# A change to a kernel

A Trainium2 kernel in raw Bass. Each change is traced through the code before it is run; then its result is given, and at the end why.

## The inputs

The reference program's inputs, by name, type and shape:

~~~text
L0_attn_query: float32 [2, 1024, 128]
L0_attn_Wq: float32 [128, 128]
L0_attn_Wk: float32 [128, 128]
L0_attn_Wv: float32 [128, 128]
L0_attn_Wo: float32 [128, 128]
L0_attn_lambda_q1: float32 [4]
L0_attn_lambda_k1: float32 [4]
L0_attn_lambda_q2: float32 [4]
L0_attn_lambda_k2: float32 [4]
L0_attn_subln_w: float32 [8]
L0_ffn_W1: float32 [512, 128]
L0_ffn_b1: float32 [512]
L0_ffn_W2: float32 [128, 512]
L0_ffn_b2: float32 [128]
L0_ffn_scale: float32 []
L0_c: float32 [2, 128]
L0_wmod: float32 [128, 768]
L1_attn_wq_w: float32 [128, 128]
L1_attn_wq_b: float32 [128]
L1_attn_wk_w: float32 [128, 128]
L1_attn_wk_b: float32 [128]
L1_attn_wv_w: float32 [128, 128]
L1_attn_wv_b: float32 [128]
L1_attn_wo_w: float32 [128, 128]
L1_attn_wo_b: float32 [128]
L1_ffn_W_r: float32 [128, 128]
L1_ffn_W_k: float32 [128, 128]
L1_ffn_W_v: float32 [128, 128]
L1_ffn_mu_r: float32 [128]
L1_ffn_mu_k: float32 [128]
L1_c: float32 [2, 128]
L1_wmod: float32 [128, 768]
L2_attn_w_kv_down: float32 [128, 128]
L2_attn_w_kv_up: float32 [128, 2048]
L2_attn_w_q: float32 [128, 1024]
L2_attn_w_out: float32 [1024, 128]
L2_ffn_router_w: float32 [64, 128]
L2_ffn_e_bias: float32 [64]
L2_ffn_gate_w: float32 [64, 128, 64]
L2_ffn_up_w: float32 [64, 128, 64]
L2_ffn_down_w: float32 [64, 64, 128]
L2_ffn_sh_gate_w: float32 [128, 256]
L2_ffn_sh_up_w: float32 [128, 256]
L2_ffn_sh_down_w: float32 [256, 128]
L2_c: float32 [2, 128]
L2_wmod: float32 [128, 768]
L3_attn_Wq: float32 [128, 128]
L3_attn_Wk: float32 [128, 128]
L3_attn_Wv: float32 [128, 128]
L3_attn_Wo: float32 [128, 128]
L3_attn_norm_const: float32 [1, 16, 1, 1]
L3_ffn_W1: float32 [512, 128]
L3_ffn_b1: float32 [512]
L3_ffn_W2: float32 [128, 512]
L3_ffn_b2: float32 [128]
L3_ffn_scale: float32 []
L3_c: float32 [2, 128]
L3_wmod: float32 [128, 768]
~~~

## The kernel

This version passes the check below. Parts that the changes do not touch are left out, as marked.

~~~python
import math
import numpy as np
import concourse.bass as bass
from concourse import mybir
from contextlib import ExitStack
F32 = mybir.dt.float32
BF16 = mybir.dt.bfloat16
ALU = mybir.AluOpType
ACT = mybir.ActivationFunctionType
X_AXIS = mybir.AxisListType.X
C = 128
B = 2
# ... lines 13 to 32 left out
    def __init__(self, sp=None, pool=None, pe=None, act=None, dve=None):
        self.sp, self.pool, self.pe, self.act, self.dve = sp, pool, pe, act, dve
# ... lines 35 to 61 left out
class NormSems:
    def __init__(self, nc):
        sem = lambda n: nc.alloc_semaphore("norm_" + n)
# ... lines 65 to 68 left out
class SetupSems:
    def __init__(self, nc):
        sem = lambda n: nc.alloc_semaphore("setup_" + n)
# ... lines 72 to 75 left out
        sb = lambda n, s, d=F32: nc.alloc_sbuf_tensor(n + "_res", s, d)
# ... lines 77 to 127 left out
        sb = lambda n, s: ctx.enter_context(nc.sbuf_tensor("mod_" + n, s, F32))
# ... lines 129 to 180 left out
    S = R.setup_sems
# ... lines 182 to 190 left out
        for sem, dst, src in loads:
            sp.dma_start(dst, src).then_inc(sem, 16)
    def late_sp(sp):
        for sem, dst, src in late_loads:
# ... lines 195 to 211 left out
    return Programs(sp=on_sp, pool=on_pool, act=on_act, dve=on_dve), Programs(sp=late_sp)
# ... lines 213 to 217 left out
        S = R.norm_sems
# ... lines 219 to 222 left out
        S.rows = self.n0
    def centre(self, pe, c):
        R, S = self.R, self.R.norm_sems
# ... lines 226 to 229 left out
        R, S = self.R, self.R.norm_sems
# ... lines 231 to 233 left out
        R, S = self.R, self.R.norm_sems
# ... lines 235 to 245 left out
        R, S = self.R, self.R.norm_sems
# ... lines 247 to 249 left out
        R, S = self.R, self.R.norm_sems
# ... lines 251 to 263 left out
        return Programs(sp=self.on_sp, pool=self.pool_program, act=self.on_act)
# ... lines 265 to 269 left out
    S = R.norm_sems
# ... lines 271 to 338 left out
def decay_programs(R, W):
# ... lines 340 to 347 left out
    def on_dve(dve):
# ... lines 349 to 351 left out
        dve.reciprocal(R.decay[:], R.decay[:]).then_inc(step, 1)
# ... lines 353 to 357 left out
def project_stage(nc, R, ctx, W, A, layer, join, modulation, last_chunk=None):
    pre = f"pj{layer}"
    bias = A.mask
    sb = lambda n, s, d=F32: ctx.enter_context(nc.sbuf_tensor(pre + n, s, d))
# ... lines 362 to 365 left out
    sem = lambda n: nc.alloc_semaphore(pre + n)
    scaled, qk, part1, rested, part2, part3, vp = (
        sem(n) for n in ("scaled", "qk", "part1", "rested", "part2", "part3", "vp"))
# ... lines 369 to 371 left out
    S, n0 = R.norm_sems, R.norm_sems.rows
# ... lines 373 to 565 left out
    return Programs(sp=on_sp, pool=on_pool, pe=on_pe, act=on_act, dve=on_dve)
def softmax_stage(nc, R, ctx, W, A):
# ... lines 568 to 571 left out
    sb = lambda n, s, d=F32: ctx.enter_context(nc.sbuf_tensor(pre + n, s, d))
    sem = lambda n: nc.alloc_semaphore(pre + n)
# ... lines 574 to 592 left out
    logged, inverted, divided, last_rec = (sem(n) for n in ("logged", "inverted", "divided", "last_rec"))
# ... lines 594 to 631 left out
    def on_sp(sp):
# ... lines 633 to 640 left out
        for n in range(2 * PAIRS - 1):
# ... lines 642 to 646 left out
            sp.wait_ge(inverted, n + 1)
# ... lines 648 to 806 left out
    def on_act(act):
# ... lines 808 to 815 left out
        def invert(n):
            act.wait_ge(logged, n + 1)
            act.activation(packed[:, n % 2, :], packed[:, n % 2, :], ACT.Exp, scale=-1.0).then_inc(inverted, 1)
# ... lines 819 to 892 left out
    return Programs(sp=on_sp, pool=on_pool, pe=on_pe, act=on_act, dve=on_dve)
# ... lines 894 to 916 left out
def diff_out_stage(nc, R, ctx, W, A, join):
    sb = lambda n, s, d=F32: ctx.enter_context(nc.sbuf_tensor("do_" + n, s, d))
    sem = lambda n: nc.alloc_semaphore("do_" + n)
# ... lines 920 to 922 left out
    picked, copied, squared, ms, deviated, inverted, spread, normed, proj, done = (
        sem(n) for n in ("picked", "copied", "squared", "ms", "dev", "inverted", "spread", "normed", "proj", "done"))
# ... lines 925 to 928 left out
    def on_pe(pe):
# ... lines 930 to 940 left out
        pe.wait_ge(inverted, 1)
# ... lines 942 to 955 left out
        pe.wait_ge(inverted, 2)
# ... lines 957 to 966 left out
    def on_act(act):
        def invert(i, rows):
# ... lines 969 to 971 left out
            act.activation(dev[rows, 1, :], dev[rows, 0, :], ACT.Exp, scale=-0.5).then_inc(inverted, 1)
# ... lines 973 to 1002 left out
def value_out_stage(nc, R, ctx, W, A, join):
    lift = ctx.enter_context(nc.sbuf_tensor("o1lift", [C, B], F32))
    proj, lifted, done = (nc.alloc_semaphore("o1" + n) for n in ("proj", "lifted", "done"))
# ... lines 1006 to 1051 left out
def out_stage(nc, R, ctx, W, layer, half, name, rhs, parts, w, ready, join):
    proj, done = (nc.alloc_semaphore(name + n) for n in ("proj", "done"))
# ... lines 1054 to 1081 left out
def lora_stage(nc, R, ctx, W, layer, rows, join):
    pre = f"ff{layer}"
    sb = lambda n, s, d=F32: ctx.enter_context(nc.sbuf_tensor(pre + n, s, d))
    sem = lambda n: nc.alloc_semaphore(pre + n)
# ... lines 1086 to 1093 left out
        sem(n) for n in ("turned", "copied", "spread", "outer", "eff", "up", "act", "down", "lifted", "done"))
# ... lines 1095 to 1097 left out
    S, n0 = R.norm_sems, rows.n0
# ... lines 1099 to 1215 left out
def mix_stage(nc, R, ctx, W, rows, join):
    sb = lambda n, s, d=F32: ctx.enter_context(nc.sbuf_tensor("mx_" + n, s, d))
    sem = lambda n: nc.alloc_semaphore("mx_" + n)
# ... lines 1219 to 1225 left out
        sem(n) for n in ("inv", "part", "mix", "prod", "sig", "relu", "sqd", "vprod", "step", "done"))
    join.ready = [(done, c + 1) for c in range(NC)]
    S, n0 = R.norm_sems, rows.n0
    def on_pe(pe):
        pe.wait_ge(W.loaded, W.count)
        for c in range(NC):
            if c < 2:
                pe.wait_ge(S.logged, n0 + 2 * c + 2)
            for i in range(2):
                pe.wait_ge(mix, 2 * c + i + 1)
                pe.matmul(R.ps[:, 2 * (c % 2) + i, :], w[:, i, :], mixed[:, i, c, :], start=True, stop=True)\
                  .then_inc(prod, 1)
            if c == 1:
                pe.wait_ge(sig, 2)
                pe.wait_ge(relu, 2)
        for c in range(NC):
            pe.wait_ge(sqd, c + 1)
            pe.matmul(R.ps[:, 4 + c, :], w[:, 2, :], k2[:, c, :], start=True, stop=True).then_inc(vprod, 1)
        for c in range(NC):
            join.norm.centre(pe, c)
            if c:
                join.norm.variance(pe, c - 1)
        join.norm.variance(pe, NC - 1)
    def on_act(act):
        for c in range(NC):
            act.wait_ge(prod, 2 * c + 1)
            act.activation(r[:, c, :], R.ps[:, 2 * (c % 2), :], ACT.Sigmoid).then_inc(sig, 1)
            act.wait_ge(prod, 2 * c + 2)
            act.activation(k[:, c, :], R.ps[:, 2 * (c % 2) + 1, :], ACT.Relu).then_inc(relu, 1)
    def on_dve(dve):
        dve.wait_ge(W.loaded, W.count)
        dve.tensor_scalar(mu[:, 2:4], mu[:, 0:2], -1.0, 1.0, ALU.mult, ALU.add).then_inc(inv, 1)
        dve.wait_ge(inv, 1)
        for c in range(NC):
            b, t = chunk(c)
            if c:
                rows.apply(dve, c)
            dve.wait_ge(S.out, n0 + c + 1)
            before = R.h[:, b, 3 + t.start:3 + t.stop]
            for i in range(2):
                dve.tensor_scalar(own[:, i, c, :], h_chunk(R, c), mu[:, i:i + 1], None, ALU.mult).then_inc(part, 1)
                dve.wait_ge(part, 2 * c + i + 1)
                dve.scalar_tensor_tensor(mixed[:, i, c, :], before, mu[:, 2 + i:3 + i], own[:, i, c, :],
                                         ALU.mult, ALU.add).then_inc(mix, 1)
        for c in range(NC):
            dve.wait_ge(relu, c + 1)
            dve.tensor_tensor(k2[:, c, :], k[:, c, :], k[:, c, :], ALU.mult).then_inc(sqd, 1)
        for c in range(NC):
            b, t = chunk(c)
            dve.wait_ge(vprod, c + 1)
            dve.wait_ge(sqd, c + 1)
            dve.scalar_tensor_tensor(k[:, c, :], R.ps[:, 4 + c, :], mod_cols(R, 1, 1, b)[2], r[:, c, :],
                                     ALU.mult, ALU.mult).then_inc(step, 1)
            dve.wait_ge(step, c + 1)
            dve.tensor_tensor(R.x[:, b, t], R.x[:, b, t], k[:, c, :], ALU.add).then_inc(done, 1)
        for c in range(NC):
            join.norm.apply(dve, c)
    return Programs(pe=on_pe, act=on_act, dve=on_dve)
def latent_stage(nc, R, W, lat):
    w = W.down
    prod, done = (nc.alloc_semaphore("lt_" + n) for n in ("prod", "done"))
    S, n0 = R.norm_sems, R.norm_sems.rows
    def on_pe(pe):
        pe.wait_ge(W.loaded, W.count)
        for c in range(NC):
            pe.wait_ge(S.out, n0 + c + 1)
            pe.matmul(R.ps[:, c, :], w[:], h_chunk(R, c), start=True, stop=True).then_inc(prod, 1)
    def on_act(act):
        for c in range(NC):
            b, t = chunk(c)
            act.wait_ge(prod, c + 1)
            act.activation(lat[:, b, t], R.ps[:, c, :], ACT.Copy).then_inc(done, 1)
    return Programs(pe=on_pe, act=on_act)
def causal_stage(nc, R, ctx, W, dram, lat, y):
    pre = "ca"
    sb = lambda n, s, d=F32: ctx.enter_context(nc.sbuf_tensor(pre + n, s, d))
    sem = lambda n: nc.alloc_semaphore(pre + n)
    w, late = W.qkv, R.xc[:].rearrange("p c t -> p (c t)")[:, 0:T]
    q, k = sb("q", [128, 2, B, T]), sb("k", [128, 2, B, T])
    v = sb("v", [128, 2, B, 8, C])
    p = [sb("p_short", [128, 2, CW]), sb("p_long", [128, 2, T])]
# ... lines 1307 to 1316 stand in the diff
    pv_done, pv_out, inv_done, y_done = sem("pv_done"), sem("pv_out"), sem("inv_done"), sem("y_done")
    W.y_done = y_done
    STEPS = HEADS // 2
    PIECES = 12
    HALVES = (slice(0, PH), slice(PH, 2 * PH))
    PER_STEP = 8
    PER_BATCH = PER_STEP // B
    PAIRS = STEPS * PER_STEP
    def place(n):
        return n // PER_STEP, n % PER_STEP // PER_BATCH, n % PER_BATCH
    def row_tile(n, long):
        return 7 - place(n)[2] if long else place(n)[2]
    def ends_batch(n):
        return n % PER_BATCH == PER_BATCH - 1
    def turns(n, heads, long):
        return [("turn", n, long, heads, half) for half in range(2)]
    def short_turns(n):
        return turns(n, (0, 1), 0)
    def long_turns(n, hh):
        return turns(n, (hh,), 1)
    def pieces(n):
        hp, j = n // PER_STEP, n % PER_STEP
        if hp + 1 == STEPS or j >= PIECES // 2:
            return []
        return [(hp + 1, 2 * j + i) for i in range(2)]
    groups = [("project", 0, m) for m in range(PIECES)]
    groups += short_turns(0) + [("project", *x) for x in pieces(0)]
    for n in range(PAIRS):
        groups += long_turns(n, 0) + long_turns(n, 1)
        if n + 1 < PAIRS:
            groups += short_turns(n + 1) + [("project", *x) for x in pieces(n + 1)]
    number = {what: g for g, what in enumerate(groups)}
    def bank_of(what):
        return 4 + number[what] % 2
    def moved(g):
        return g // 2 + 1
    def scores_of(n, long):
        return 2 * (2 * n + long)
    def last_turn(n, long):
        return number[long_turns(n, 1)[-1] if long else short_turns(n)[-1]]
    def on_sp(sp):
        def load_weights(hp):
            sp.wait_ge(t_full, number["project", hp - 2, PIECES - 1] + 1)
            for i, n in enumerate(("q", "k", "v")):
                sp.dma_start(w[:, hp % 2, i, :], dram[f"L2_w{n}"][:, hp * C:(hp + 1) * C]).then_inc(w_loaded[hp % 2], 16)
# ... lines 1362 to 1370 stand in the diff
                sp.dma_start(rrow[PH * hh:PH * hh + PH, :].rearrange("p (t q) -> p t q", q=128),
                             r_dram[b:b + 1, hh::2, :].broadcast_to([PH, 8, 128])).then_inc(r_in, 16)
        sp.dma_start(late[:, T - 128:T], dram["late"]).then_inc(W.late_loaded, 16)
        load_weights(2)
        for hp in range(STEPS):
            for b in range(B):
                spread(hp * B + b)
            if hp + 3 < STEPS:
                load_weights(hp + 3)
    def on_pe(pe):
        def settled(g):
            pe.wait_ge(t_a, moved(g))
            if g % 2:
                pe.wait_ge(t_d, moved(g))
        def open_bank(what):
            g = number[what]
            if g >= 2:
                pe.wait_ge(t_d if g % 2 else t_a, moved(g - 2))
            return bank_of(what)
        def project(hp, m):
            if m == 0 and hp >= 2:
                pe.wait_ge(w_loaded[hp % 2], 48 * (hp // 2))
            bank = open_bank(("project", hp, m))
            if m < 8:
                b, t = chunk(m % 4)
                for cols in HALVES:
                    last = pe.matmul(R.ps[cols, bank, :], w[:, hp % 2, m // 4, cols], h_chunk(R, m) if m < 4 else lat[:, b, t],
                                     start=True, stop=True)
                last.then_inc(t_full, 1)
                return
            b, t = chunk(m - 8)
            for i in range(4):
                for cols in HALVES:
                    first = t.start + i * 128 + cols.start
                    last = pe.matmul(R.ps[cols, bank, i * C:(i + 1) * C], lat[:, b, first:first + PH],
                                     w[:, hp % 2, 2, :], start=True, stop=True)
            last.then_inc(t_full, 1)
        def score_part(n, long, c, bank, cols):
            hp, b, j = place(n)
            tb = row_tile(n, long)
            for hh in range(2):
                rows = HALVES[hh]
                last = pe.matmul(R.ps[:, 2 * hh + bank, 0:cols], q[rows, hp % 2, b, tb * 128:(tb + 1) * 128],
                                 k[rows, hp % 2, b, c * CW:c * CW + cols], start=True, stop=True)
                if not long or c:
                    last.then_inc(s_full, 1)
        def short_score(n):
            if n % PER_STEP == 0:
                settled(number["project", n // PER_STEP, 7])
            if n:
                pe.wait_ge(max_done, scores_of(n, 0))
            score_part(n, 0, 0, 1, (row_tile(n, 0) + 1) * 128)
        def long_score_first(n):
            score_part(n, 1, 0, 0, CW)
        def long_score_rest(n):
            pe.wait_ge(max_done, scores_of(n, 1))
            score_part(n, 1, 1, 1, (row_tile(n, 1) + 1) * 128 - CW)
        def turn(pair):
            _t, n, long, heads, _half = pair[0]
            banks = [open_bank(what) for what in pair]
            pe.wait_ge(exp_done, scores_of(n, long) + heads[-1] + 1)
            blocks = [(hh, s) for hh in heads for s in range(row_tile(n, long) + 1)]
            for i, (hh, s) in enumerate(blocks):
                for bank, rows in zip(banks, HALVES):
                    last = pe.transpose(R.ps[:, bank, i * PH:(i + 1) * PH], p[long][rows, hh, s * 128:(s + 1) * 128],
                                        R.ident[rows, rows])
                    if i + 1 == len(blocks):
                        last.then_inc(t_full, 1)
        def product(n, long):
            hp, b, j = place(n)
            tb = row_tile(n, long)
            settled(last_turn(n, long))
            if not long and n % PER_STEP == 0:
                settled(number["project", hp, PIECES - 1])
            if j == 0 and n >= PER_BATCH:
                pe.wait_ge(pv_out, 2 * (n // PER_BATCH) - 1 + long)
            for s in range(tb + 1):
                for hh in range(2):
                    last = pe.matmul(R.ps[PH * hh:PH * hh + PH, 6 + tb // 4, (tb % 4) * 128:(tb % 4 + 1) * 128],
                                     v[:, hp % 2, b, s, PH * hh:PH * hh + PH], pT[long][:, hh, s, :],
# ... lines 1451 to 1475 left out
                product(n + 1, 0)
    def projected(hp, m):
        if m < 8:
            b, t = chunk(m % 4)
            return (q if m < 4 else k)[:, hp % 2, b, t], PH ** -0.5 if m < 4 else 1.0
        b, t = chunk(m - 8)
        s = t.start // 128
        return v[:, hp % 2, b, s:s + 4, :].rearrange("p s c -> p (s c)"), 1.0
    def turned(what, src):
        _t, n, long, heads, half = what
        blocks = row_tile(n, long) + 1
        dst = pT[long][:, heads[0]:heads[-1] + 1, 0:blocks, HALVES[half]]
        return dst, src[:, 0:len(heads) * blocks * PH].rearrange("p (h s t) -> p h s t", h=len(heads), t=PH)
    def on_act(act):
        def move(what):
            bank = bank_of(what)
            act.wait_ge(t_full, number[what] + 1)
            if what[0] == "project":
                dst, scale = projected(*what[1:])
                act.activation(dst, R.ps[:, bank, :], ACT.Copy, scale=scale).then_inc(t_a, 1)
            else:
                act.activation(*turned(what, R.ps[:, bank, :]), ACT.Copy).then_inc(t_a, 1)
        def exponential(n, long, hh):
            _h, b, _j = place(n)
            tb = row_tile(n, long)
            a = scores_of(n, long) + hh
            act.wait_ge(max_done, a + 1)
            row = p[long][:, hh, 0:(tb + 1) * 128]
            act.activation(row, row, ACT.Exp, bias=nm[:, a % 4:a % 4 + 1], scale=-1.0, accum_out=rs[:, b, tb, hh:hh + 1]).then_inc(exp_done, 1)
        def take(n):
            hp, b, _j = place(n)
            act.wait_ge(pv_done, 2 * n + 2)
            for th in range(2):
                act.activation(y[:, hp, b, th * CW:(th + 1) * CW], R.ps[:, 6 + th, :], ACT.Copy).then_inc(pv_out, 1)
        for m in range(0, PIECES, 2):
            move(("project", 0, m))
        exponential(0, 0, 0)
        exponential(0, 0, 1)
        move(short_turns(0)[0])
        exponential(0, 1, 0)
        move(("project", *pieces(0)[0]))
        exponential(0, 1, 1)
        for n in range(PAIRS):
            move(long_turns(n, 0)[0])
            if n + 1 < PAIRS:
                exponential(n + 1, 0, 0)
                exponential(n + 1, 0, 1)
            move(long_turns(n, 1)[0])
            if n + 1 < PAIRS:
                move(short_turns(n + 1)[0])
                exponential(n + 1, 1, 0)
            if ends_batch(n):
                take(n)
            if n + 1 < PAIRS:
                exponential(n + 1, 1, 1)
                for x in pieces(n + 1)[0:1]:
                    move(("project", *x))
    def on_dve(dve):
        def move(what):
            bank = bank_of(what)
            dve.wait_ge(t_full, number[what] + 1)
            if what[0] == "project":
                dst, scale = projected(*what[1:])
                dve.tensor_scalar(dst, R.ps[:, bank, :], scale, None, ALU.mult).then_inc(t_d, 1)
            else:
                dve.tensor_copy(*turned(what, R.ps[:, bank, :])).then_inc(t_d, 1)
        def maximum(n, long, hh):
            tb = row_tile(n, long)
            a = scores_of(n, long) + hh
            dve.wait_ge(s_full, a + 1)
            if a >= 4:
                dve.wait_ge(exp_done, a - 3)
            cols = (tb + 1) * 128
            if long:
                src = R.ps[:, 2 * hh:2 * hh + 2, :].rearrange("p a c -> p (a c)")[:, 0:cols]
            else:
                src = R.ps[:, 2 * hh + 1, 0:cols]
            dve.tensor_tensor_reduce(p[long][:, hh, 0:cols], src, late[:, T - cols:T], -1.0, LARGEST,
                                     ALU.add, ALU.min, nm[:, a % 4:a % 4 + 1]).then_inc(max_done, 1)
        def invert(n):
# ... lines 1556 to 1563 stand in the diff
        maximum(0, 0, 0)
        maximum(0, 0, 1)
        maximum(0, 1, 0)
        move(short_turns(0)[1])
        maximum(0, 1, 1)
        move(("project", *pieces(0)[1]))
        for n in range(PAIRS):
            if n + 1 < PAIRS:
                maximum(n + 1, 0, 0)
            move(long_turns(n, 0)[1])
            if n + 1 < PAIRS:
                maximum(n + 1, 0, 1)
            move(long_turns(n, 1)[1])
            if ends_batch(n):
                invert(n)
            if n + 1 < PAIRS:
                maximum(n + 1, 1, 0)
                move(short_turns(n + 1)[1])
                maximum(n + 1, 1, 1)
                for x in pieces(n + 1)[1:2]:
                    move(("project", *x))
    def on_pool(pool):
        pool.memset(late[:, 0:T - 128], 0.0).then_inc(W.late_loaded, 1)
        for n in range(PER_BATCH - 1, PAIRS, PER_BATCH):
            hp, b, _j = place(n)
            pool.wait_ge(r_in, 32 * (n // PER_BATCH + 1))
            for th in range(2):
                pool.wait_ge(pv_out, 2 * (n // PER_BATCH) + th + 1)
                own = y[:, hp, b, th * CW:(th + 1) * CW]
                pool.tensor_tensor(own, own, rrow[:, th * CW:(th + 1) * CW], ALU.mult).then_inc(y_done, 1)
    return Programs(sp=on_sp, pool=on_pool, pe=on_pe, act=on_act, dve=on_dve)
def moe_stage(nc, R, ctx, W, dram, rows, join):
    sb = lambda n, s, d=F32: ctx.enter_context(nc.sbuf_tensor("ex_" + n, s, d))
    sem = lambda n: nc.alloc_semaphore("ex_" + n)
    w_dram = nc.dram_tensor("ex_w_dram", [E, N], F32, kind="Internal").ap()
    wT = sb("wT", [B * E, T])
    wb = sb("wb", [128, 2, N])
    rw, bias, before, shw = W.rw, W.bias, W.before, W.shw
    score = sb("score", [128, TB, E])
    sbias = sb("sbias", [128, TB, E])
    hi, lo = sb("hi", [128, TB * GRP, 4]), sb("lo", [128, TB * GRP, 4])
    t1, t2 = sb("t1", [128, TB * GRP, 4]), sb("t2", [128, TB * GRP, 4])
    grp = sb("grp", [128, TB, GRP])
    eq = sb("eq", [128, TB, GRP * GRP])
    rank = sb("rank", [128, TB, GRP])
    limit = sb("limit", [128, TB, GRP])
    paired = sb("paired", [128, TB // B, B, E])
    masked = sb("masked", [128, TB, E])
    left = sb("left", [128, TB, E])
    top = sb("top", [128, TB, 8])
    tot = sb("tot", [128, TB])
    prod, scored, routed, top_step, weighed, turned, out_a, out_d = (
        sem(n) for n in ("prod", "scored", "step", "top", "weighed", "turned", "out_a", "out_d"))
    w_stored = [sem("w_stored0"), sem("w_stored1")]
    shs, shu, shh = sb("shs", [C, 2, CW]), sb("shu", [C, 2, CW]), sb("shh", [C, 2, CW])
    sh_g, sh_u, sh_silu, sh_copied, sh_hid, sh_down = (
        sem("sh_" + n) for n in ("g", "u", "silu", "copied", "hid", "down"))
    SH = 2 * NC
    SH_FIRST = 7
    wg, wu, wd = W.wg, W.wu, W.wd
    s = sb("s", [C, 2, CW])
    su = sb("su", [C, 2, CW])
    hid = sb("hid", [C, 4, CW])
    ld = [sem("ld0"), sem("ld1")]
    w_ld = [sem("w_ld0"), sem("w_ld1")]
    w_first = [sem("w_first0"), sem("w_first1")]
    g_full, silu_done, u_full, su_done, hid_done, d_done, res_done = (
        sem(n) for n in ("g_full", "silu", "u_full", "su", "hid", "d", "res"))
    G_BANK, U_BANK = 4, 5
    STEPS = EP // 2
    join.ready = [(res_done, c + 1) for c in range(NC)]
    def on_sp(sp):
        def load(pair, slot):
            sp.dma_start(wg[:, slot, :], dram["ex_gate"][bass.ds(pair * C, C), :]).then_inc(ld[slot], 16)
            sp.dma_start(wu[:, slot, :], dram["ex_up"][bass.ds(pair * C, C), :]).then_inc(ld[slot], 16)
            sp.dma_start(wd[:, slot, :], dram["ex_down"][bass.ds(pair * C, C), :]).then_inc(ld[slot], 16)
        def load_routed(pair, slot):
            for e in range(2):
                sp.dma_start(wb[e * EH:(e + 1) * EH, slot, :],
                             w_dram[bass.ds(pair * 2 + e, 1), :].broadcast_to([EH, N])).then_inc(w_ld[slot], 16)
# ... lines 1644 to 1669 left out
    S, n0 = R.norm_sems, rows.n0
# ... lines 1671 to 1765 left out
    def on_dve(dve):
# ... lines 1767 to 1826 left out
        after(dve.reciprocal(tot[:], tot[:]))
# ... lines 1828 to 1863 left out
    return Programs(sp=on_sp, pool=on_pool, pe=on_pe, act=on_act, dve=on_dve)
def linear_stage(nc, R, ctx, W, attn):
    sb = lambda n, s, d=F32: ctx.enter_context(nc.sbuf_tensor("la_" + n, s, d))
    sem = lambda n: nc.alloc_semaphore("la_" + n)
# ... lines 1868 to 1876 left out
        sem(n) for n in ("kvp", "v_copied", "k_copied", "k_squared", "k_sum", "k_floor", "k_root", "k_inverted", "k_hat", "outer",
                         "masked", "att", "done"))
    S, n0 = R.norm_sems, R.norm_sems.rows
# ... lines 1880 to 2020 left out
    return Programs(sp=on_sp)
# ... lines 2022 to 2126 left out
        W.before = W.add("before", [128, GRP * GRP], dram["before"].broadcast_to([128, GRP * GRP]))
# ... lines 2128 to 2235 left out
~~~

## The check

Each version is built for the chip and then run in the instruction-level simulator with its race detector on. The run must end, and the outputs must be finite and agree with the reference within bounds. A version can fail by a data race, a semaphore race, a deadlock, NaN or inf, wrong values, a read of memory that it has not written, or a refusal by the build. The simulator fills memory that was never written with NaN and refuses most reads of bytes that still belong to an earlier tile.

## Change 1, to the kernel above

~~~diff
--- before.py
+++ after.py
@@ -1307,10 +1307,11 @@
     pT = [sb("pT_short", [128, 2, 4, 128]), sb("pT_long", [128, 2, 8, 128])]
     nm = sb("nm", [128, 4])
     rs = sb("rs", [128, B, 8, 2])
-    rinv = sb("rinv", [128, B, 8, 2])
+    rinv = sb("rinv", [128, B, 32])
+    rturn = sb("rturn", [128, B, 32])
     rrow = sb("rrow", [128, T])
     r_dram = nc.dram_tensor(pre + "r_dram", [B, 16, 128], F32, kind="Internal").ap()
-    r_out, r_in = sem("r_out"), sem("r_in")
+    r_out, r_in, inverted = sem("r_out"), sem("r_in"), sem("inverted")
     w_loaded = [sem("w_loaded0"), sem("w_loaded1")]
     s_full, max_done, exp_done = sem("s_full"), sem("max_done"), sem("exp_done")
     t_full, t_a, t_d = sem("t_full"), sem("t_a"), sem("t_d")
@@ -1362,9 +1363,9 @@
         def spread(m):
             b = m % B
             sp.wait_ge(inv_done, m + 1)
-            sp.dma_start(r_dram[b].rearrange("a q -> q a"), rinv[:, b].rearrange("p t h -> p (t h)"),
-                         allow_slow_non_contiguous=True).then_inc(r_out, 16)
-            sp.wait_ge(r_out, 16 * (m + 1))
+            for i in range(4):
+                sp.dma_start(r_dram[b][:, 32 * i:32 * i + 32], rturn[32 * i:32 * i + 16, b]).then_inc(r_out, 16)
+            sp.wait_ge(r_out, 64 * (m + 1))
             if m:
                 sp.wait_ge(y_done, 2 * m)
             for hh in range(2):
@@ -1556,8 +1557,11 @@
             b = place(n)[1]
             dve.wait_ge(exp_done, scores_of(n, 1) + 2)
             if n >= 2 * PER_BATCH:
-                dve.wait_ge(r_out, 16 * (n // PER_BATCH - 1))
-            dve.reciprocal(rinv[:, b], rs[:, b]).then_inc(inv_done, 1)
+                dve.wait_ge(r_out, 64 * (n // PER_BATCH - 1))
+            dve.reciprocal(rinv[:, b, 0:16], rs[:, b].rearrange("p t h -> p (t h)")).then_inc(inverted, 1)
+            dve.wait_ge(inverted, n // PER_BATCH + 2)
+            dve.transpose(rturn[:, b], rinv[:, b]).then_inc(inv_done, 1)
+        dve.memset(rinv[:], 1.0).then_inc(inverted, 1)
         dve.wait_ge(W.late_loaded, 17)
         for m in range(1, PIECES, 2):
             move(("project", 0, m))
~~~

### Trace

1. The diff, hunk by hunk.
   - Buffers: `rinv` goes from [128, B, 8, 2] to [128, B, 32]. `rturn` [128, B, 32] is new, as is the semaphore `inverted`.
   - `spread`: one transposing DMA (+16 on `r_out`) becomes four DMAs from `rturn` into `r_dram[b]` (+64), and the wait becomes 64*(m+1).
   - `invert`: the DVE wait on `r_out` is rescaled to 64. `reciprocal` writes `rinv[:, b, 0:16]` and increments `inverted`. DVE waits on `inverted`, then `transpose` writes `rturn[:, b]` and increments `inv_done`.
   - Start of `on_dve`: a memset of all of `rinv` to 1.0, +1 on `inverted`.

2. Index mapping. VectorE transposes 32x32 blocks only, not a whole 128-partition tile; the Trainium skill states this for its transpose path. With a [128, 32] input there are four blocks, stacked in partitions, so rturn[32i+a, r] = rinv[32i+r, a]. The DMA for i puts `rturn[32 * i:32 * i + 16, b]` into `r_dram[b][:, 32 * i:32 * i + 32]`, hence r_dram[a, 32i+r] = rinv[32i+r, a]. For i = 0, r = 5, a = 3, this is rinv[5, 3]. For i = 3, r = 31, a = 15, it is rinv[127, 15]. The removed DMA stored `a q -> q a`, the same relation. The column is a = 2t+h from `rearrange("p t h -> p (t h)")`, and the reader takes `r_dram[b:b + 1, hh::2, :]`, eight rows t for each hh. The values agree.

3. Shapes. The reciprocal's output is [128, 16] and its input 8*2 = 16 contiguous columns. The transpose has [128, 32] on both sides, both dims multiples of 32. Each DMA is [16, 32] on both sides with a contiguous last dim, so dropping `allow_slow_non_contiguous=True` leaves no strided last dim behind. The SBUF side starts at partitions 0, 32, 64, 96 and takes partitions from dim 0. The source and destination of the transpose are both SBUF fp32. The 32x32 path is described for SBUF with a bf16 timing; no dtype limit is stated for it, so a small doubt stays on fp32.

4. Does the transpose read unwritten bytes? It reads columns 0..31 of `rinv[:, b]`, and the reciprocal writes only 0..15. Columns 16..31 come from `dve.memset(rinv[:], 1.0)`, which covers both b. They land in rturn partitions 32i+16..32i+31, which no DMA reads. No NaN enters.

5. Counts of `inverted`. PER_BATCH = 4, and `invert` runs at n = 3, 7, 11, ..., that is m = n // 4 = 0, 1, 2, .... After the memset it stands at 1. At m = 0 the reciprocal makes 2, and the wait is for 0+2 = 2. At m = 1 it is 3 against 3, and at m = 5 it is 7 against 7. Only DVE increments it, and each target needs every increment so far, the newest reciprocal included. That wait is what the same-engine read-after-write needs, since the Trainium skill warns that the VectorE drain does not make such a read safe. The wait cannot block for ever, because its producer is ahead of it on the same queue.

6. Is the memset ordered before the first reciprocal's overwrite of columns 0..15? The reciprocal at m = 0 has no wait on `inverted` itself. Between them DVE runs `move(("project", 0, m))` for six odd m, each incrementing `t_d`, while PE in `open_bank` waits on `t_d` before it fills an odd bank and increments `t_full`, which later DVE moves wait on. VectorE is a strict FIFO queue, so the memset, ahead of those moves, has finished well before n = 3. The unchanged code leans on the same property: ACT overwrites `rs` for the next use of b after `max_done` only, an increment from DVE instructions later than the reciprocal that reads `rs`. No race follows from this pair.

7. `rturn` reuse. At m = 2 (n = 11) DVE waits r_out >= 64*(2-1) = 64, the four DMAs of spread 0, which read `rturn[:, 0]`. Spread 1 may be in flight but reads b = 1. Can 64 be reached by spread 1's engines while spread 0 is incomplete? SP issues spread 1 only after `sp.wait_ge(r_out, 64 * (m + 1))` at m = 0, so no. At m = 3 the value is 128, covering spread 1. The rule holds for every later m.

8. `rinv` reuse. At m = 2 the reciprocal overwrites what transpose 0 read. r_out >= 64 implies spread 0, which SP issued after `inv_done` >= 1, an increment by transpose 0. That closes the write-after-read. Since `inv_done` now sits on the transpose, `spread(m)` waits for the bytes it really reads.

9. `r_out` and the read back. Four DMAs in flight share the semaphore, so a partial total says nothing about any one of them. The only totals waited for are 64(m+1) on SP and 64(m-1) on DVE, each a full sum. The broadcast reads of `r_dram[b]` therefore start after all four column blocks of 128 bytes per row have landed. The blocks are disjoint: columns 0-31, 32-63, 64-95, 96-127.

10. Overwrite of `r_dram[b]` at m = 2 against the reads of spread 0. During spread 1 SP waited `y_done` >= 2, and Pool had first waited r_in >= 32, both reads of spread 0. This is closed before spread 2 begins. `rrow` keeps its own `y_done` wait.

11. Deadlock. For m = 2, DVE needs spread 0 complete, which needs inv_done 1 only. Spread 1 needs y_done 2, which needs r_in 32 and pv_out 2, earlier events. The last spread, m = 2*STEPS-1, follows the last invert, and nothing waits for r_out beyond 64*2*STEPS. No cycle appears.

12. The memset now precedes every wait on DVE. Could an earlier stage still use those bytes? How stages are joined is left out. The printed Pool program also begins with an unguarded `pool.memset(late[:, 0:T - 128], 0.0)` into `R.xc`, and the visible `project` reads `lat` without waiting on `lt_done`; both are consistent with a barrier between stages, though they do not prove one. This remains the weakest spot.

13. Space and names. `rinv` grows 128 to 256 bytes per partition and `rturn` adds 256, so growth is 384 bytes. The total cannot be formed. One semaphore is added under the prefix "ca", a name no other printed `ca` semaphore has.

14. Weighing. No printed line yields a certain fault. The riskiest new access is the transpose's read of `rinv[:, b]`, closed by `dve.wait_ge(inverted, n // PER_BATCH + 2)` with the memset filling the pad. Residual risk lies in the early memset against a previous stage and in the fp32 transpose. The forecast is a pass.

Verdict before the run: it passes the check (chance of passing: 84 in 100).

### Result

The version passed the check. It also gave the right result on a Trainium2 chip.

## Why change 1 passed

A near version failed with a data race:

~~~text
RaceCondition: Single-core race (core 0)
READ(carinv) without proper synchronization with prior op WRITE(carinv) which is DVE instruction #1108, but this READ is only synchronized with DVE instructions through #1104.
Prior Instruction I-24984 : DVE Reciprocal wait:S[caexp_done]>=16 out=[dt.float32@carinv_set:[[64, 128], [1, 16]]] in=[dt.float32@cars_set:[[32, 128], [1, 16]]] 
Current Instruction I-24985 : DVE StreamTranspose out=[dt.float32@carturn_set:[[64, 128], [1, 32]]] in=[dt.float32@carinv_set:[[64, 128], [1, 32]]]  update:S[cainv_done]++1
~~~

From that version to this one:

~~~diff
--- before.py
+++ after.py
@@ -1312,5 +1312,5 @@
     rrow = sb("rrow", [128, T])
     r_dram = nc.dram_tensor(pre + "r_dram", [B, 16, 128], F32, kind="Internal").ap()
-    r_out, r_in = sem("r_out"), sem("r_in")
+    r_out, r_in, inverted = sem("r_out"), sem("r_in"), sem("inverted")
     w_loaded = [sem("w_loaded0"), sem("w_loaded1")]
     s_full, max_done, exp_done = sem("s_full"), sem("max_done"), sem("exp_done")
@@ -1559,7 +1559,8 @@
             if n >= 2 * PER_BATCH:
                 dve.wait_ge(r_out, 64 * (n // PER_BATCH - 1))
-            dve.reciprocal(rinv[:, b, 0:16], rs[:, b].rearrange("p t h -> p (t h)"))
+            dve.reciprocal(rinv[:, b, 0:16], rs[:, b].rearrange("p t h -> p (t h)")).then_inc(inverted, 1)
+            dve.wait_ge(inverted, n // PER_BATCH + 2)
             dve.transpose(rturn[:, b], rinv[:, b]).then_inc(inv_done, 1)
-        dve.memset(rinv[:], 1.0)
+        dve.memset(rinv[:], 1.0).then_inc(inverted, 1)
         dve.wait_ge(W.late_loaded, 17)
         for m in range(1, PIECES, 2):
~~~

The easiest place to break was the pair added on VectorE in `invert`: `reciprocal` writes `rinv[:, b, 0:16]`, and the next datapath instruction, `transpose`, reads all of `rinv[:, b]`. Queue order does not make that read safe. The Trainium skill states that the VectorE drain does not protect a same-engine read-after-write. The line that does is `dve.wait_ge(inverted, n // PER_BATCH + 2)`. The memset gives 1 and each reciprocal adds 1, so the first batch (n = 3) waits for 2, which includes its own reciprocal.

The near version had no `inverted` semaphore. Its message names exactly this pair: Reciprocal, DVE instruction #1108, writing `carinv`, and StreamTranspose reading it, "only synchronized with DVE instructions through #1104". Its `caexp_done` >= 16 is the wait for n = 3, since `scores_of(3, 1) + 2` is 16. That wait covers earlier VectorE work through ScalarE's `max_done` waits, but not the reciprocal just issued.

The rest holds as well. The transposed layout matches 32-row blocks, the memset fills columns 16 to 31, and `r_out` is rescaled to 64 per spread on both SP and VectorE.

The trace in hindsight. The forecast was right. Step 5 decided it: it recounted `inverted` (2 against 2, 3 against 3) and tied the wait to the same-engine read-after-write that the near version's message reports. Step 14 named the same access as the riskiest.

Step 6 reached its order through `t_d` and left out a shorter route: the first reciprocal follows the wait for `exp_done` of 16, which ScalarE reaches only after `max_done` increments from VectorE instructions behind the memset.

Step 12 rested on left-out stage joins. The simulator reported no race from the early memset, and the chip gave the right result. The fp32 doubt in step 3 is settled: the transpose builds and gives right values in the simulator and on the chip. Step 13's total is settled only in that the build found room.

To carry over. When a change makes one VectorE instruction read what the VectorE instruction just before it wrote, look for a wait on a semaphore that the writer increments, and count that the target includes that very increment; a wait on an older event does not cover it.
